# A change to a kernel

A Trainium2 kernel in Tile for eight cores. Each change is traced through the code before it is run; then its result is given, and at the end why.

## The kernel

This version passes the check below. Parts that the changes do not touch are left out, as marked.

~~~python
import numpy as np
import ml_dtypes
import concourse.bass as bass
from concourse import mybir
F32 = mybir.dt.float32
F16 = mybir.dt.float16
BF = mybir.dt.bfloat16
I16 = mybir.dt.int16
U32 = mybir.dt.uint32
ALU = mybir.AluOpType
ACT = mybir.ActivationFunctionType
AX = mybir.AxisListType
EPS = 1e-5
IF_ENG = (mybir.EngineType.PE, mybir.EngineType.Activation, mybir.EngineType.DVE)
SQ = 6
def input_shard_spec():
    return {"L0_attn_x": (("core_a", "core_b", "hbm"), None, None)}
def _tables():
    p = np.arange(128)
    rho = p % 8
    eye = np.eye(128, dtype=np.float32)
    cols = []
# ... lines 23 to 27 left out
    cols.append(np.tile(np.arange(8, dtype=np.float32), (128, 1)))
# ... lines 29 to 33 left out
    J = np.zeros((96, 8, 8, 32), np.float32)
# ... lines 35 to 49 left out
    J = J.reshape(96, 4, 2, 8, 32).transpose(0, 1, 3, 2, 4)
    JJ = np.concatenate([J.reshape(96, 2048), Jc.reshape(96, 256), Jb.reshape(96, 512)], 1)
    r = np.arange(32)[:, None]
    bb = np.arange(64)[None, :]
    M = np.where(((bb <= r) | (bb >= 33 + r)) & (bb >= 1), 0.0, np.where(bb < 32, -8192.0, 8192.0))
    Q1 = np.concatenate([Q1, np.tile(M[:, None, :], (1, 8, 1)).reshape(32, 512).astype(np.float32)], 1)
    early = np.concatenate([eye.astype(b), np.ascontiguousarray(c32.astype(np.float32)).view(b)], 1)
    return np.ascontiguousarray(early), JJ.astype(b), Q1.astype(b)
def kernel(tc, ins, outs):
# ... lines 59 to 72 left out
    ):
        def A_(shape, dt, name):
            return pA.tile(shape, dt, name=name, tag="A")
        def B_(shape, dt, name):
            return pB.tile(shape, dt, name=name, tag="B")
        def R_(shape, dt, name):
            return pR.tile(shape, dt, name=name, tag="R")
        def C_(shape, dt, name):
            return pC.tile(shape, dt, name=name, tag="C")
        V, S, P, T = nc.vector, nc.scalar, nc.gpsimd, nc.tensor
        def W(shape, dt, name):
            return wp.tile(shape, dt, name=name)
        ones = W([128, 256], BF, "ones")
# ... lines 86 to 126 left out
        S.copy(out=eye16[:], in_=eye)
        e32t = W([128, 128], F32, "e32t")
        S.copy(out=e32t[:], in_=eye)
# ... lines 130 to 139 left out
        lom = c32[:, o + 37:o + 39]
# ... lines 141 to 189 left out
        for _ in range(13):
# ... lines 191 to 195 left out
        V.tensor_copy(out=xT[:], in_=pt[:])
# ... lines 197 to 203 left out
        V.tensor_copy(out=wvT[:], in_=pt[:])
# ... lines 205 to 209 left out
        def rot_steps():
# ... lines 211 to 217 left out
            gnT = wk.tile([128, 3, 128], BF, name="gnT", tag="gnT")
# ... lines 219 to 222 left out
            for k in range(6, 1, -1):
                gk = wk.tile([128, 3, 128], F16, name="gk", tag="gk")
# ... lines 225 to 230 left out
                if k > 2:
                    w16 = wk.tile([128, 3, 128], F16, name="ew", tag="ew")
# ... lines 233 to 235 left out
            ex = wk.tile([128, 3, 128], F32, name="ex", tag="ex")
            V.tensor_add(ex[:], pe[:], ga[:])
            yield
            for s in range(SQ + 1):
                e16 = wk.tile([128, 3, 128], F16, name="e16", tag="ew")
# ... lines 241 to 244 left out
                eT = wk.tile([128, 3, 128], F16, name="eT", tag="gk")
# ... lines 246 to 251 left out
                ex2 = wk.tile([128, 3, 128], F32, name="ex", tag="ex")
# ... lines 253 to 258 left out
            f32_ = wk.tile([128, 128], F32, name="f32_", tag="df")
            P.tensor_add(f32_[:], ex[:, 0], ex[:, 1])
            f2 = wk.tile([128, 128], F32, name="f2", tag="xnp")
            V.tensor_add(f2[:], f32_[:], pe[:])
            f16_ = wk.tile([128, 128], F16, name="f16_", tag="ew")
# ... lines 264 to 266 left out
            fT = wk.tile([128, 128], F16, name="fT", tag="gk")
# ... lines 268 to 271 left out
            f3 = wk.tile([128, 128], F32, name="f3", tag="df")
# ... lines 273 to 289 left out
        for r in range(4):
            T.transpose(pt[:, r], kwn[:, r], eye)
        S.copy(out=kwT[:].rearrange("c h b -> c (h b)"), in_=pt[:].rearrange("c a b -> c (a b)"))
        kwd = W([128, 8, 64], F16, "kwd")
        V.memset(kwd[:, :, 0:1], 0.0)
# ... lines 295 to 303 left out
        def prep_pk(t):
            pk = (A_ if t == 0 else B_)([128, 8, 33], F32, "pk")
            for qi in range(16):
                q = 16 * t + qi
                T.matmul(pk[:], lhsT=xm[:, q], rhs=kwT[:, :, 31 - q:64 - q], start=(qi == 0), stop=False)
            T.matmul(pk[:], lhsT=q1[:, 128 * t:128 * t + 128], rhs=kbn[:], start=False, stop=True)
            S.copy(out=ka[:, t], in_=pk[:])
            V.tensor_copy(out=kab[:, t], in_=pk[:, :, 0::32])
            V.tensor_sub(dk[:, t], ka[:, t, :, 1:33], ka[:, t, :, 0:32])
        fr = W([128, 2, 8], F32, "fr")
        V.tensor_scalar(out=fr[:], in0=th0[:], scalar1=7.5, scalar2=8.5, op0=ALU.mult, op1=ALU.add)
        vv = W([128, 2, 4, 8], F32, "vv")
        V.reciprocal(out=vv[:, :, 0, :], in_=fr[:])
        t15 = W([128, 2, 8], F32, "t15")
        V.tensor_scalar(out=t15[:], in0=th1[:], scalar1=-1.0, scalar2=15.5, op0=ALU.mult, op1=ALU.add)
        for t in range(2):
            V.scalar_tensor_tensor(out=vv[:, t, 1, :], in0=vv[:, t, 0, :], scalar=nlc[:, t:t + 1], in1=t15[:, t, :], op0=ALU.mult, op1=ALU.add)
        V.scalar_tensor_tensor(out=vv[:, :, 2, :], in0=vv[:, :, 0, :], scalar=rho, in1=vv[:, :, 1, :], op0=ALU.mult, op1=ALU.add)
        t16 = W([128, 2, 8], F32, "t16")
        V.tensor_scalar(out=t16[:], in0=t15[:], scalar1=0.5 - 2.0 ** -18, scalar2=None, op0=ALU.add)
        V.scalar_tensor_tensor(out=vv[:, :, 3, :], in0=vv[:, :, 0, :], scalar=-256.0, in1=t16[:], op0=ALU.mult, op1=ALU.add)
        ss = W([128, 2, 4, 3, 8], BF, "ss")
        r1 = W([128, 2, 4, 8], F32, "r1")
        V.tensor_copy(out=ss[:, :, :, 0, :], in_=vv[:])
        V.tensor_sub(r1[:], vv[:], ss[:, :, :, 0, :])
        V.tensor_copy(out=ss[:, :, :, 1, :], in_=r1[:])
# ... lines 330 to 332 left out
        def rstep(n=1):
            for _ in range(n):
                next(rs_it, None)
        def prep_xo():
            for k in range(2):
                for hh in range(2):
                    px = A_([128, 512], F32, "px")
                    T.matmul(px[:], lhsT=xTr[:, 4 * k:4 * k + 4, :].rearrange("c s p -> c (s p)"), rhs=owx[:, 4 * hh:4 * hh + 4, :], start=True, stop=True)
                    S.copy(out=xo[:, k, 4 * hh:4 * hh + 4].rearrange("p a b -> p (a b)"), in_=px[:])
            nc.sync.dma_start(out=xoE[0:8, :], in_=xo[0:1, 0])
            nc.sync.dma_start(out=xoE[8:16, :], in_=xo[127:128, 1])
# ... lines 344 to 346 left out
        for t in range(2):
            T.transpose(pt[:, 128 * t:128 * t + 128], ss[:, t].rearrange("p a b c -> p (a b c)"), eye)
        S.copy(out=sT[:], in_=pt[:])
        fb = W([128, 2, 8, 64], F16, "fb")
        P.tensor_copy(out=fb[:], in_=fr[:].unsqueeze(3).to_broadcast([128, 2, 8, 64]))
        pt = B_([128, 128], BF, "pt")
        T.transpose(pt[:], own[:], eye)
        owT = W([128, 128], BF, "owT")
        S.copy(out=owT[:], in_=pt[:])
        owx = W([128, 8, 128], BF, "owx")
        xTr = W([128, 8, 32], BF, "xTr")
        S.copy(out=xTr[:], in_=xT[:].rearrange("c (p s) -> c s p", s=8))
        P.tensor_mul(owx[:], owT[:].unsqueeze(1).to_broadcast([128, 8, 128]), mhd.unsqueeze(2).to_broadcast([128, 8, 128]))
        rstep()
        kbf = W([32, 8, 64], F16, "kbf")
# ... lines 362 to 364 left out
        V.tensor_scalar(out=fl[:, 0:16], in0=fr[:].rearrange("p t h -> p (t h)"), scalar1=2.0, scalar2=None, op0=ALU.is_lt)
        V.tensor_reduce(out=fl[:, 16:17], in_=fl[:, 0:16], axis=AX.X, op=ALU.max)
        pf = B_([1, 1], F32, "pfl")
        T.matmul(pf[:], lhsT=fl[:, 16:17], rhs=ones[:, 0:1], start=True, stop=True)
        fli = W([1, 1], mybir.dt.int32, "fli")
        V.tensor_copy(out=fli[:], in_=pf[:])
# ... lines 371 to 373 left out
        V.tensor_copy(out=u2[:, :, 0, :], in_=vv[:, :, 1, :])
        V.scalar_tensor_tensor(out=u2[:, :, 1, :], in0=vv[:, :, 0, :], scalar=255.0, in1=vv[:, :, 1, :], op0=ALU.mult, op1=ALU.add)
        n2 = W([128, 2, 2, 8], I16, "n2")
        S.activation(n2[:], u2[:], ACT.Relu)
        n2f = W([128, 2, 2, 8], F32, "n2f")
        V.tensor_scalar(out=n2f[:], in0=n2[:], scalar1=31.0, scalar2=None, op0=ALU.min)
        e2 = W([128, 2, 2, 8], F32, "e2")
        V.tensor_sub(e2[:], n2f[:], u2[:])
        cnt = W([128, 2, 2, 8], F32, "cnt")
        V.scalar_tensor_tensor(out=cnt[:, :, 0, :], in0=e2[:, :, 0, :], scalar=0.0, in1=n2f[:, :, 0, :], op0=ALU.is_lt, op1=ALU.add)
        V.scalar_tensor_tensor(out=cnt[:, :, 1, :], in0=e2[:, :, 1, :], scalar=0.0, in1=n2f[:, :, 1, :], op0=ALU.is_le, op1=ALU.add)
        V.tensor_scalar(out=cnt[:, :, 1, :], in0=cnt[:, :, 1, :], scalar1=-1.0, scalar2=32.0, op0=ALU.mult, op1=ALU.add)
        keep = W([128, 2, 2, 8], F32, "keep")
        V.tensor_scalar(out=keep[:, :, 0, :], in0=e2[:, :, 0, :], scalar1=0.0, scalar2=None, op0=ALU.is_ge)
        V.tensor_scalar(out=keep[:, :, 1, :], in0=e2[:, :, 1, :], scalar1=0.0, scalar2=None, op0=ALU.is_le)
        def prep_nd(t):
            pu = B_([128, 256], F32, "puc")
            T.matmul(pu[:], lhsT=sT[:, 128 * t:128 * t + 128], rhs=jt[:, 2048:2304], start=True, stop=True)
            ncx = wk.tile([128, 256], I16, name="ncx", tag="nt")
            S.activation(ncx[:], pu[:], ACT.Relu)
            ec = wk.tile([128, 256], F16, name="ec", tag="ee")
            V.scalar_tensor_tensor(out=ec[:], in0=ncx[:], scalar=31.0, in1=pu[:], op0=ALU.min, op1=ALU.subtract)
            V.scalar_tensor_tensor(out=ndk[:, t].rearrange("p a b -> p (a b)"), in0=ec[:], scalar=0.0,
                                   in1=dk[:, t].rearrange("p a b -> p (a b)"), op0=ALU.is_lt, op1=ALU.mult)
        def prep_edge(t):
            ts_ = slice(128 * t, 128 * t + 128)
            cn = A_([128, 512], F32, "cn")
            T.matmul(cn[:], lhsT=sT[:, ts_], rhs=jt[:, 2304:2816], start=True, stop=False)
            T.matmul(cn[:], lhsT=q1[:, ts_], rhs=q1[:, 256:768], start=False, stop=True)
            ci = wk.tile([128, 512], I16, name="ci", tag="nt")
            civ = ci[:].rearrange("p (h e b) -> p h e b", h=8, e=2)
            cnv = cn[:].rearrange("p (h e b) -> p h e b", h=8, e=2)
            S.activation(civ[:, :, 0, :], cnv[:, :, 0, :], ACT.Relu)
            S.activation(civ[:, :, 1, :], cnv[:, :, 1, :], ACT.Relu, scale=-1.0, bias=c32t)
            kd = A_([128, 8, 64], F32, "kd")
            T.matmul(kd[:], lhsT=q1[:, ts_], rhs=kbf[:], start=True, stop=False)
            T.matmul(kd[:], lhsT=xT[:, ts_], rhs=kwd[:], start=False, stop=True)
            pr = wk.tile([128, 512], F32, name="pr", tag="pr")
            V.scalar_tensor_tensor(out=pr[:], in0=ci[:], scalar=32.0, in1=kd[:].rearrange("p a b -> p (a b)"), op0=ALU.min, op1=ALU.mult)
            V.tensor_reduce(out=red[:, t], in_=pr[:].rearrange("p (h e b) -> p h e b", h=8, e=2), axis=AX.X, op=ALU.add)
            tm = wk.tile([128, 2, 8], F32, name="tm", tag="tm")
            V.tensor_mul(tm[:, 0], cnt[:, t, 0], kab[:, t, :, 0])
# ... lines 416 to 421 left out
        def stage_edge(t, zp):
            T.matmul(zp, lhsT=edT[:, 128 * t:128 * t + 128], rhs=xoE[:], start=False, stop=True, skip_group_check=True)
        def ln_stats(xr, both):
            st = wk.tile([128, 6], F32, name="st", tag="st")
            mv = wk.tile([128, 2], F32, name="mv", tag="mv")
            V.bn_stats(out=st[:], in_=xr)
            V.bn_aggr(out=mv[:], in_=st[:])
            n = 2 if both else 1
            pv = wk.tile([128, 2], F32, name="pv", tag="pv")
            V.tensor_scalar(out=pv[:, 0:1], in0=mv[:, 1:2], scalar1=EPS, scalar2=None, op0=ALU.add)
            if both:
                V.tensor_scalar(out=pv[:, 1:2], in0=mv[:, 1:2], scalar1=1.0 + EPS, scalar2=EPS * EPS, op0=ALU.mult, op1=ALU.add)
            rs = wk.tile([128, 2], F32, name="rs", tag="rs")
            P.tensor_tensor(out=rs[:, 0:n], in0=pv[:, 0:n], in1=mhalf[:, 0:n], op=ALU.pow)
# ... lines 436 to 439 left out
        def stage_u(t, k):
            ts_ = slice(128 * t, 128 * t + 128)
            uu = []
            for bb in range(2):
                b = 2 * k + bb
                u_ = A_([128, 512], F32, "uu")
                T.matmul(u_[:], lhsT=sT[:, ts_], rhs=jt[:, 512 * b:512 * b + 512], start=True, stop=True)
                uu.append(u_)
            return uu
        def stage_wb(t, k, bb, nd, ww):
            for s2 in range(2):
                s = 4 * k + 2 * bb + s2
                wv = ww[:].rearrange("p (h s q) -> p h s q", h=8, s=2)[:, :, s2, :]
                T.matmul(wv, lhsT=eye16[:], rhs=ka[:, t, :, 0:32], start=True, stop=False)
                T.matmul(wv, lhsT=(dle[:, s] if s < 7 else eye16[:]), rhs=dk[:, t], start=False, stop=False)
                T.matmul(wv, lhsT=deq[:, s], rhs=nd, start=False, stop=True)
        def stage_mat(t, k, uu=None):
            ts_ = slice(128 * t, 128 * t + 128)
            am = wk.tile([128, 8, 4, 32], F16, name="am", tag="am")
            if uu is None:
                uu = stage_u(t, k)
            ww = [A_([128, 512], F32, "ww") for _ in range(2)]
            for bb in range(2):
                stage_wb(t, k, bb, ndk[:, t], ww[bb])
            nt = wk.tile([128, 1024], I16, name="nt", tag="nt")
            w16 = wk.tile([128, 1024], F16, name="w16", tag="w16")
            ee = wk.tile([128, 1024], F16, name="ee", tag="ee")
            for bb in range(2):
                sb = slice(512 * bb, 512 * bb + 512)
                S.activation(nt[:, sb], uu[bb][:], ACT.Relu)
                V.scalar_tensor_tensor(out=ee[:, sb], in0=nt[:, sb], scalar=31.0, in1=uu[bb][:], op0=ALU.min, op1=ALU.subtract)
            for bb in range(2):
                S.copy(out=w16[:, 512 * bb:512 * bb + 512], in_=ww[bb][:])
            ea = ee
            V.tensor_scalar(out=ea[:].bitcast(I16), in0=ee[:].bitcast(I16), scalar1=0x7fff, scalar2=None, op0=ALU.bitwise_and)
            dd = wk.tile([128, 2, 512], F16, name="dd", tag="dd")
            V.tensor_mul(dd[:], ea[:].rearrange("p (b x) -> p b x", b=2), fb[:, t].rearrange("p a b -> p (a b)").unsqueeze(1).to_broadcast([128, 2, 512]))
            gg = dd[:].rearrange("p b x -> p (b x)")
            V.tensor_scalar(out=gg, in0=dd[:].rearrange("p b x -> p (b x)"), scalar1=1.0, scalar2=1.0, op0=ALU.min, op1=ALU.subtract)
            V.tensor_mul(am[:].rearrange("p h (b s) q -> p b h (s q)", b=2), gg.rearrange("p (b h x) -> p b h x", b=2, h=8),
                         w16[:].rearrange("p (b h x) -> p b h x", b=2, h=8))
            return am
        def stage_z(t, k, am, zp):
            ec_ = am[:, :, 0, 0] if k == 0 else am[:, :, 3, 31]
            V.tensor_mul(ec_, ec_, keep[:, t, k])
            aps = B_([128, 8, 128], F16, "aps")
            for h in range(8):
                T.transpose(aps[:, h], am[:, h].rearrange("p s q -> p (s q)"), eye16[:])
            aT = wk.tile([128, 8, 128], F16, name="aT", tag="aT")
            S.copy(out=aT[:].rearrange("p a b -> p (a b)"), in_=aps[:].rearrange("p a b -> p (a b)"))
            for h in range(8):
                T.matmul(zp, lhsT=aT[:, h], rhs=xo[:, k, h], start=(k == 0 and h == 0), stop=False, skip_group_check=True)
        def close_taps():
            rv = nc.values_load(fli[0:1, 0:1], min_val=0, max_val=128, engines=IF_ENG)
            with tc.If(rv > 0):
                for t in range(2):
                    ts_ = slice(128 * t, 128 * t + 128)
                    pk_ = ap_.tile([128, 1024], F16, name="sl0", tag="hs")
                    nd2 = pk_[:, 0:256].rearrange("p (h x) -> p h x", h=8)
# ... lines 499 to 501 left out
                    for k in range(2):
                        am = ap_.tile([128, 8, 4, 32], F16, name="sl1", tag="hs")
                        for bb in range(2):
                            b = 2 * k + bb
                            wk_ = ap_.tile([128, 1024], F16, name="sl2", tag="hs")
# ... lines 507 to 510 left out
                            S.activation(nt, uu[:], ACT.Relu)
                            V.scalar_tensor_tensor(out=ee, in0=nt, scalar=31.0, in1=uu[:], op0=ALU.min, op1=ALU.subtract)
                            V.tensor_scalar(out=ee.bitcast(I16), in0=ee.bitcast(I16), scalar1=0x7fff, scalar2=None, op0=ALU.bitwise_and)
                            V.scalar_tensor_tensor(out=dd, in0=ee, scalar=1.0, in1=fbt, op0=ALU.subtract, op1=ALU.mult)
                            V.tensor_scalar(out=dd, in0=dd, scalar1=1.0, scalar2=0.0, op0=ALU.add, op1=ALU.max)
                            V.scalar_tensor_tensor(out=dd, in0=uu[:], scalar=0.0, in1=dd, op0=ALU.is_ge, op1=ALU.mult)
                            V.scalar_tensor_tensor(out=dd, in0=uu[:], scalar=31.0, in1=dd, op0=ALU.is_le, op1=ALU.mult)
                            ww = R_([128, 512], F32, "ww2")
                            stage_wb(t, k, bb, nd2, ww)
                            V.scalar_tensor_tensor(out=am[:, :, 2 * bb:2 * bb + 2, :].rearrange("p h s q -> p h (s q)"),
                                                   in0=dd.rearrange("p (h x) -> p h x", h=8), scalar=-1.0,
                                                   in1=ww[:].rearrange("p (h x) -> p h x", h=8), op0=ALU.mult, op1=ALU.mult)
                        ec_ = am[:, :, 0, 0] if k == 0 else am[:, :, 3, 31]
                        kp = wk.tile([128, 8], F32, name="kp", tag="kp")
                        V.tensor_scalar(out=kp[:], in0=keep[:, t, k], scalar1=-1.0, scalar2=1.0, op0=ALU.mult, op1=ALU.add)
                        V.tensor_mul(ec_, ec_, kp[:])
                        aps = R_([128, 8, 128], F16, "aps2")
                        for h in range(8):
                            T.transpose(aps[:, h], am[:, h].rearrange("p s q -> p (s q)"), eye16[:])
                        aT = ap_.tile([128, 8, 128], F16, name="sl3", tag="hs")
                        S.copy(out=aT[:].rearrange("p a b -> p (a b)"), in_=aps[:].rearrange("p a b -> p (a b)"))
                        z2 = R_([128, 128], F32, "z2")
                        for h in range(8):
                            T.matmul(z2[:], lhsT=aT[:, h], rhs=xo[:, k, h], start=(h == 0), stop=(h == 7))
                        V.tensor_add(xres[:, t], xres[:, t], z2[:])
        def stage_ln(t, zp):
            X_ = R_ if t == 0 else B_
            ts_ = slice(128 * t, 128 * t + 128)
            xr = wk.tile([128, 128], F32, name="xr", tag="xr")
            V.tensor_add(xr[:], zp, xres[:, t])
            mv, rs = ln_stats(xr[:], True)
            xnp = wk.tile([128, 128], F32, name="xnp", tag="xnp")
            V.tensor_scalar(out=xnp[:], in0=xr[:], scalar1=mv[:, 0:1], scalar2=rs[:, 1:2], op0=ALU.subtract, op1=ALU.mult)
            pt = X_([128, 128], F32, "pt")
            T.transpose(pt[:], xnp[:], eye32)
            V.tensor_scalar(out=xn32[:, ts_], in0=pt[:], scalar1=lng32[:, 0:1], scalar2=lng32[:, 1:2], op0=ALU.mult, op1=ALU.add)
            S.activation(xn16[:, ts_], pt[:], ACT.Identity, scale=lng32[:, 0:1], bias=lng32[:, 1:2])
            V.tensor_scalar(out=x1[:, t], in0=xr[:], scalar1=mv[:, 0:1], scalar2=rs[:, 0:1], op0=ALU.subtract, op1=ALU.mult)
        wds = [W([128, 8], F32, "wd%d" % t) for t in range(2)]
        def gating(t, xT32, g32, gb, X_=None):
            pl = (X_ or B_)([128, 8], F32, "pl")
            lg = wk.tile([128, 8], F32, name="lg", tag="lg")
            T.matmul(pl[:], lhsT=xT32[:, 128 * t:128 * t + 128], rhs=g32[:], start=True, stop=True)
            if gb is not None:
                V.tensor_add(lg[:], pl[:], gb[:])
            else:
                V.tensor_copy(out=lg[:], in_=pl[:])
            m8 = wk.tile([128, 8], F32, name="m8", tag="m8")
            i8 = wk.tile([128, 8], U32, name="i8", tag="i8")
            V.max_with_indices(m8[:], i8[:], lg[:])
            i8f = wk.tile([128, 2], F32, name="i8f", tag="i8f")
            d = wk.tile([128, 1], F32, name="d", tag="d")
            V.tensor_sub(d[:], m8[:, 0:1], m8[:, 1:2])
            th = wk.tile([128, 1], F32, name="th", tag="th")
            S.activation(th[:], d[:], ACT.Tanh, scale=0.5)
            V.tensor_copy(out=i8f[:], in_=i8[:, 0:2])
            w12 = wk.tile([128, 2], F32, name="w12", tag="w12")
            V.tensor_scalar(out=w12[:, 0:1], in0=th[:], scalar1=0.5, scalar2=0.5, op0=ALU.mult, op1=ALU.add)
            V.tensor_scalar(out=w12[:, 1:2], in0=th[:], scalar1=-0.5, scalar2=0.5, op0=ALU.mult, op1=ALU.add)
            oh = wk.tile([128, 2, 8], F32, name="oh", tag="oh")
            for j in range(2):
# ... lines 572 to 575 left out
        def up0(t, e2):
            ts_ = slice(128 * t, 128 * t + 128)
            hs = ap_.tile([128, 2, 4, 128], F16, name="hs", tag="hs")
            for ee_ in range(2):
                ph = A_([128, 512], F32, "ph")
                e = 2 * e2 + ee_
                for k in range(4):
                    pv_ = ph[:, 128 * k:128 * k + 128]
                    T.matmul(pv_, lhsT=w1v[:, e, k, :], rhs=xn16[:, ts_], start=True, stop=False)
                    T.matmul(pv_, lhsT=b1v[:, e, k, :], rhs=ones[:, 0:128], start=False, stop=True)
                S.activation(hs[:, ee_].rearrange("p k q -> p (k q)"), ph[:], ACT.Gelu)
            return hs
        def accum(t, e, ps, init, macc):
            if e == 0 and init is None:
                V.tensor_scalar(out=macc, in0=ps, scalar1=wds[t][:, 0:1], scalar2=None, op0=ALU.mult)
            else:
                V.scalar_tensor_tensor(out=macc, in0=ps, scalar=wds[t][:, e:e + 1], in1=(init if e == 0 else macc), op0=ALU.mult, op1=ALU.add)
        macc = W([128, 2, 128], F32, "macc")
        def down0(t, e2, hs):
            pp = A_([128, 2, 128], F32, "dn")
            for ee_ in range(2):
                e = 2 * e2 + ee_
                ps = pp[:, ee_]
                for k in range(4):
                    T.matmul(ps, lhsT=hs[:, ee_, k], rhs=w2s[:, e, k], start=(k == 0), stop=False, skip_group_check=True)
                T.matmul(ps, lhsT=ones[:, 0:128], rhs=b2s[:, e], start=False, stop=True, skip_group_check=True)
            for ee_ in range(2):
                accum(t, 2 * e2 + ee_, pp[:, ee_], None, macc[:, t])
# ... lines 604 to 606 left out
        def abel(t):
            pa = B_([128, 128], F32, "pab")
            T.matmul(pa[:], lhsT=xn16[:, 128 * t:128 * t + 128], rhs=abw[:], start=True, stop=False)
            T.matmul(pa[:], lhsT=ones[:, 0:128], rhs=abb, start=False, stop=True)
            S.activation(ab[:, t], pa[:], ACT.Gelu)
            jk = wk.tile([128, 128], F32, name="jk", tag="jk")
            V.scalar_tensor_tensor(out=jk[:], in0=ab[:, t], scalar=1.0, in1=mwa[:], op0=ALU.mult, op1=ALU.mult, accum_out=sab[:, t:t + 1])
            V.scalar_tensor_tensor(out=xa[:, t], in0=x1[:, t], scalar=2.0, in1=ab[:, t], op0=ALU.mult, op1=ALU.add)
        x2 = W([128, 2, 128], F32, "x2")
        x2T = W([128, 2, 256], F16, "x2T")
        def mix(t):
            ts_ = slice(128 * t, 128 * t + 128)
            pt = B_([128, 128], F32, "pt")
            T.transpose(pt[:], macc[:, t], eye32)
            mT = wk.tile([128, 128], F32, name="mT", tag="oT")
            S.copy(out=mT[:], in_=pt[:])
            pn = B_([128, 129], F32, "pn")
            T.matmul(pn[:], lhsT=mT[:], rhs=rot[:], start=True, stop=True)
            sm = wk.tile([128, 1], F32, name="sm", tag="sm")
            V.tensor_add(sm[:], pn[:, 128:129], sab[:, t:t + 1])
            th = wk.tile([128, 1], F32, name="th", tag="th")
            S.activation(th[:], sm[:], ACT.Tanh, scale=0.5, bias=mixb32[:])
            if t == 1:
                S.activation(tl[:, 0:1], th[0:1, :], ACT.Exp)
            df = wk.tile([128, 128], F32, name="df", tag="df")
            V.tensor_sub(df[:], pn[:, 0:128], ab[:, t])
            g = wk.tile([128, 1], F32, name="g", tag="d")
            V.tensor_scalar(out=g[:], in0=th[:], scalar1=0.5, scalar2=0.5, op0=ALU.mult, op1=ALU.add)
            xr = wk.tile([128, 128], F32, name="xr", tag="xr")
            V.scalar_tensor_tensor(out=xr[:], in0=df[:], scalar=g[:], in1=xa[:, t], op0=ALU.mult, op1=ALU.add)
            mv, rs = ln_stats(xr[:], False)
            V.tensor_scalar(out=x2[:, t], in0=xr[:], scalar1=mv[:, 0:1], scalar2=rs[:, 0:1], op0=ALU.subtract, op1=ALU.mult)
            pt = B_([128, 128], F32, "pt")
            T.transpose(pt[:], x2[:, t], eye32)
            S.copy(out=x2T[:, 0, ts_], in_=pt[:])
            V.tensor_sub(x2T[:, 1, ts_], pt[:], x2T[:, 0, ts_])
        acc = C_([128, 2, 128], F32, "acc")
        uu00 = stage_u(0, 0)
# ... lines 645 to 649 left out
        prep_xo()
        prep_nd(1)
        rstep()
        m01 = stage_mat(0, 1)
        stage_z(0, 0, m00, zp0)
        rstep()
        m10 = stage_mat(1, 0)
        prep_edge(0)
        stage_z(0, 1, m01, zp0)
        stage_edge(0, zp0)
        rstep()
        zp1 = acc[:, 1]
        m11 = stage_mat(1, 1)
        prep_edge(1)
        close_taps()
        stage_ln(0, zp0)
        stage_z(1, 0, m10, zp1)
        rstep()
        gating(0, xn32, gate32, gateb, R_)
        stage_z(1, 1, m11, zp1)
        stage_edge(1, zp1)
        rstep()
        for c4 in range(4):
            P.memset(bz[:, 1408 * c4:1408 * c4 + 1408], 0.0)
        nc.sync.dma_start(out=b1s[0:1], in_=ins["L0_ffn_b1"][:, :].rearrange("(a e) f -> a e f", a=1))
        nc.sync.dma_start(out=abb[0:1, :], in_=ins["L0_ffn_abel_b"][:].rearrange("(a c) -> a c", a=1))
        nc.sync.dma_start(out=b2s[0:1], in_=ins["L0_ffn_b2"][:, :].rearrange("(a e) f -> a e f", a=1))
        nc.sync.dma_start(out=qvb[0:1, :], in_=ins["L1_attn_qkv_b"][256:384].rearrange("(a c) -> a c", a=1))
        nc.sync.dma_start(out=prb[0:1, :], in_=ins["L1_attn_proj_b"][:].rearrange("(a c) -> a c", a=1))
        qs = W([128, 4, 256], F16, "qs")
        qm = W([128, 4, 256], F16, "qm")
        ks = W([128, 4, 256], F16, "ks")
        va = W([128, 2, 16, 17], F16, "va")
        P.memset(va[:], 1.0)
        mx = W([128, 2, 4, 4, 32], F16, "mx")
        P.memset(mx[:], 0.0)
        x3 = W([128, 2, 128], F32, "x3")
        x3T16 = W([128, 256], F16, "x3T16")
        x3T32 = W([128, 256], F32, "x3T32")
        def qkv(t):
            ts_ = slice(128 * t, 128 * t + 128)
            hi = wk.tile([128, 1024], F16, name="hi", tag="g2")
            for r in (1, 0):
                pq = A_([128, 512], F32, "pq")
                for g in range(4):
                    o_ = pq[:, 128 * g:128 * g + 128]
                    for hl in range(2):
                        T.matmul(o_, lhsT=qkT[:, r, g], rhs=x2T[:, hl, ts_], start=(hl == 0), stop=False)
                    T.matmul(o_, lhsT=qkb[:, r, g], rhs=ones[:, 0:128], start=False, stop=True)
                S.copy(out=hi[:, 512 * r:512 * r + 512], in_=pq[:])
                V.scalar_tensor_tensor(out=(qs if r == 0 else ks)[:, :, ts_], in0=hi[:, 512 * r:512 * r + 512].rearrange("p (g q) -> p g q", g=4), scalar=lom[:, r:r + 1],
                                       in1=pq[:].rearrange("p (g q) -> p g q", g=4), op0=ALU.mult, op1=ALU.add)
            pv_ = B_([128, 128], F32, "pv")
            for hl in range(2):
                T.matmul(pv_[:], lhsT=x2T[:, hl, ts_], rhs=vwT[:], start=(hl == 0), stop=False)
            T.matmul(pv_[:], lhsT=ones[:, 0:128], rhs=qvb, start=False, stop=True)
            S.copy(out=va[:, t, :, 0:8], in_=pv_[:].rearrange("p (h d) -> p h d", h=16))
            V.tensor_sub(va[:, t, :, 8:16], pv_[:].rearrange("p (h d) -> p h d", h=16), va[:, t, :, 0:8])
        mxp = W([128, 2, 2, 4, 4], F16, "mxp")
        def rowmax_part(t, kt, pools):
            ts_ = slice(128 * t, 128 * t + 128)
            for i in range(4):
                sl = slice(32 * i, 32 * i + 32)
                psc = pools[i % len(pools)]([128, 4, 128], F32, "psc")
                for g in range(4):
                    T.matmul(psc[:, g], lhsT=qs[sl, g, ts_], rhs=ks[sl, g, 128 * kt:128 * kt + 128], start=True, stop=True)
                V.tensor_reduce(out=mxp[:, t, kt, :, i:i + 1], in_=psc[:], axis=AX.X, op=ALU.max, negate=True)
        def rowmax(t):
            ts_ = slice(128 * t, 128 * t + 128)
            V.tensor_tensor(out=mx[:, t, :, :, 24:25].rearrange("p g i o -> p g (i o)"), in0=mxp[:, t, 0], in1=mxp[:, t, 1], op=ALU.min)
            pm = B_([128, 4, 128], F16, "pm")
            for g in range(4):
                T.transpose(pm[:, g], mx[:, t, g].rearrange("p a b -> p (a b)"), eye16[:])
            V.tensor_add(qm[:, :, ts_], pm[:], qs[:, :, ts_])
        def att(t):
            ts_ = slice(128 * t, 128 * t + 128)
            po = (R_ if t == 0 else C_)([128, 16, 17], F32, "po")
            for i in range(4):
                sl = slice(32 * i, 32 * i + 32)
                pe_ = wk.tile([128, 4, 2, 128], F16, name="pex", tag="g2")
                for g2 in range(2):
                    pst = A_([128, 2, 2, 128], F32, "pst")
                    for gg in range(2):
                        g = 2 * g2 + gg
                        for kt in range(2):
                            T.matmul(pst[:, gg, kt], lhsT=ks[sl, g, 128 * kt:128 * kt + 128], rhs=qm[sl, g, ts_], start=True, stop=True)
                    S.activation(pe_[:, 2 * g2:2 * g2 + 2], pst[:], ACT.Exp, scale=float(1.0 / np.sqrt(np.float32(8.0))))
                for g in range(4):
                    h = 4 * g + i
                    for kt in range(2):
                        T.matmul(po[:, h, :], lhsT=pe_[:, g, kt], rhs=va[:, kt, h, :], start=(kt == 0), stop=(kt == 1))
            if t == 1:
                S.activation(tl[:, 0:1], pe_[0:1, 3, 1, 0:1], ACT.Silu)
            return po
        def proj(t, po):
            ts_ = slice(128 * t, 128 * t + 128)
            rc = wk.tile([128, 16, 1], F32, name="rc", tag="rc")
            V.reciprocal(out=rc[:], in_=po[:, :, 16:17])
            ol = wk.tile([128, 16, 8], F32, name="ol", tag="jk")
            V.tensor_copy(out=ol[:], in_=po[:, :, 8:16])
            V.tensor_add(ol[:], ol[:], po[:, :, 0:8])
            oo = wk.tile([128, 16, 8], F32, name="oo", tag="oo")
            V.tensor_mul(oo[:], ol[:], rc[:].to_broadcast([128, 16, 8]))
            pt = B_([128, 128], F32, "pt")
            T.transpose(pt[:], oo[:].rearrange("p h d -> p (h d)"), eye32)
            oT = wk.tile([128, 128], F32, name="oT", tag="oT")
            V.tensor_copy(out=oT[:], in_=pt[:])
            pp = B_([128, 128], F32, "pp")
            T.matmul(pp[:], lhsT=oT[:], rhs=prT[:], start=True, stop=False)
            T.matmul(pp[:], lhsT=ones[:, 0:128], rhs=prb, start=False, stop=True)
            xr = wk.tile([128, 128], F32, name="xr", tag="xr")
            V.tensor_add(xr[:], pp[:], x2[:, t])
            mv, rs = ln_stats(xr[:], False)
            V.tensor_scalar(out=x3[:, t], in0=xr[:], scalar1=mv[:, 0:1], scalar2=rs[:, 0:1], op0=ALU.subtract, op1=ALU.mult)
            pt = B_([128, 128], F32, "pt")
            T.transpose(pt[:], x3[:, t], eye32)
            V.tensor_copy(out=x3T32[:, ts_], in_=pt[:])
            S.copy(out=x3T16[:, ts_], in_=pt[:])
        m1v = m1s[:].rearrange("c e (p k) -> c e k p", k=2)
        m2v = m2s[:].rearrange("c e (p k) -> c e k p", k=2)
        def up1(t, e2):
            ts_ = slice(128 * t, 128 * t + 128)
            ph = A_([128, 512], F32, "ph1")
            pg = A_([128, 512], F32, "pg1")
            for m_, w_ in ((ph, m1v), (pg, m2v)):
                for ee_ in range(2):
                    e = 2 * e2 + ee_
                    for k in range(2):
                        o_ = 256 * ee_ + 128 * k
                        T.matmul(m_[:, o_:o_ + 128], lhsT=w_[:, e, k, :], rhs=x3T16[:, ts_], start=True, stop=True)
            sl_ = wk.tile([128, 512], F16, name="sl", tag="ee")
            S.activation(sl_[:], ph[:], ACT.Silu)
            sg = ap_.tile([128, 2, 2, 128], F16, name="sg", tag="hs")
            V.tensor_mul(sg[:].rearrange("p e k q -> p (e k q)"), pg[:], sl_[:])
            return sg
        def down1(t, e2, sg):
            pp = (C_ if e2 % 2 == 0 else R_)([128, 2, 128], F32, "dn")
            for ee_ in range(2):
                e = 2 * e2 + ee_
                ps = pp[:, ee_]
                for k in range(2):
                    T.matmul(ps, lhsT=sg[:, ee_, k], rhs=m3s[:, e, k], start=(k == 0), stop=(k == 1), skip_group_check=True)
            for ee_ in range(2):
                accum(t, 2 * e2 + ee_, pp[:, ee_], x3[:, t], macc[:, t])
        mine = W([128, 2, 128], BF, "mine")
        def fin(t):
            mv, rs = ln_stats(macc[:, t], False)
            V.tensor_scalar(out=mine[:, t], in0=macc[:, t], scalar1=mv[:, 0:1], scalar2=rs[:, 0:1], op0=ALU.subtract, op1=ALU.mult)
        h00 = up0(0, 0)
        abel(0)
        rstep()
        h01 = up0(0, 1)
        stage_ln(1, zp1)
        rstep()
        down0(0, 0, h00)
        h02 = up0(0, 2)
        rstep()
        gating(1, xn32, gate32, gateb)
        down0(0, 1, h01)
        rstep()
        h03 = up0(0, 3)
        down0(0, 2, h02)
        rstep(20)
        h10 = up0(1, 0)
        down0(0, 3, h03)
        abel(1)
        qkT = W([128, 2, 4, 128], BF, "qkT")
        P.memset(qkT[:], 0.0)
        vwT = W([128, 128], BF, "vwT")
        prT = W([128, 128], F32, "prT")
        pt = B_([128, 4, 128], BF, "pt")
        for r in range(3):
            T.transpose(pt[:, r], qkvn[:, r], eye)
        T.transpose(pt[:, 3], prn[:], eye)
        for r in range(2):
            for c3 in range(3):
                V.tensor_copy(out=qkT[:, r].rearrange("c g (i d) -> c g i d", i=4)[:, :, :, 8 * c3:8 * c3 + 8],
                              in_=pt[:, r].rearrange("c (g i d) -> c g i d", g=4, i=4))
        V.tensor_copy(out=vwT[:], in_=pt[:, 2])
        V.tensor_copy(out=prT[:], in_=pt[:, 3])
        qkb = W([128, 2, 4, 128], BF, "qkb")
        P.memset(qkb[:], 0.0)
        P.memset(qkb[0:1, 1].rearrange("c g (i d) -> c g i d", i=4)[:, :, :, 24:25], 1.0)
        for r in range(2):
            for c3 in range(3):
                P.tensor_copy(out=qkb[0:1, r].rearrange("c g (i d) -> c g i d", i=4)[:, :, :, 8 * c3:8 * c3 + 8],
                              in_=qkvb[:, 128 * r:128 * r + 128].rearrange("c (g i d) -> c g i d", g=4, i=4))
        h11 = up0(1, 1)
        mix(0)
        down0(1, 0, h10)
        h12 = up0(1, 2)
        down0(1, 1, h11)
        h13 = up0(1, 3)
        down0(1, 2, h12)
        down0(1, 3, h13)
        mix(1)
        qkv(0)
        rowmax_part(0, 0, [A_])
        qkv(1)
        rowmax_part(0, 1, [C_, B_, B_])
        rowmax(0)
        rowmax_part(1, 0, [C_, B_, B_])
        rowmax_part(1, 1, [C_, B_, B_])
        po0 = att(0)
        rowmax(1)
        proj(0, po0)
        po1 = att(1)
        gating(0, x3T32, wg32, None)
        proj(1, po1)
        g0 = up1(0, 0)
        g1 = up1(0, 1)
        down1(0, 0, g0)
        g2 = up1(0, 2)
        gating(1, x3T32, wg32, None)
        down1(0, 1, g1)
        g3 = up1(0, 3)
        down1(0, 2, g2)
        g10 = up1(1, 0)
        down1(0, 3, g3)
        g11 = up1(1, 1)
        every = [W([128, 8, 128], BF, "every%d" % t) for t in range(2)]
        with tc.collective(replica_groups=[list(range(8))], shared_outs=[every[0][:], every[1][:]], sems=2) as cc:
            recv = list(cc.sems)
            fin(0)
            cc.remote_dma_broadcast_einops(every[0][:], mine[:, 0], remote_sem=recv[0], repeat="R p f -> S p R f")
            cc.wait_inc(recv[0], 16, acquire=[every[0][:]])
            down1(1, 0, g10)
            g12 = up1(1, 2)
            down1(1, 1, g11)
            g13 = up1(1, 3)
            down1(1, 2, g12)
            down1(1, 3, g13)
            fin(1)
            cc.remote_dma_broadcast_einops(every[1][:], mine[:, 1], remote_sem=recv[1], repeat="R p f -> S p R f")
            cc.wait_inc(recv[1], 16, acquire=[every[1][:]])
        for t in range(2):
            eng = nc.sync if t == 0 else nc.scalar
            eng.dma_start(out=out[:, 128 * t:128 * t + 128].rearrange("r p c -> p r c"), in_=every[t][:])
~~~

## The check

Each version is built for the chip and then run in the instruction-level simulator with its race detector on. The run must end, and the outputs must be finite and agree with the reference within bounds. A version can fail by a data race, a semaphore race, a deadlock, NaN or inf, wrong values, a read of memory that it has not written, or a refusal by the build. The simulator fills memory that was never written with NaN and refuses most reads of bytes that still belong to an earlier tile. Tile gives a tile its slot at its first write; tiles of one tag take their slots in the order in which the code first writes them, while other ready work may be reordered; a deadlock over slots is found when the kernel is built. The race detector takes semaphore waits and drains, with what follows from them, as order. Queue order serves between TensorE's matmuls and transposes, except in the row-tile case below; on another engine it does not order a compute instruction's write after an earlier compute instruction's read, whatever the distance. It also counts as data races, when nothing orders them, two engines on one PSUM bank and 32-partition quadrant, reads included; two matmuls from different row tiles of one tiling mode into one bank and quadrant; and two Pool instructions in which different Q7 cores both read or both write the same 16 partitions, the cores being counted from each operand's start partition. A wait on an engine's compute instruction covers its earlier compute instructions. Most reads of SBUF or PSUM bytes last written under another tensor's name are refused, padding included.

## Change 1, to the kernel above

~~~diff
--- before.py
+++ after.py
@@ -692,13 +692,16 @@
             for r in (1, 0):
                 pq = A_([128, 512], F32, "pq")
                 for g in range(4):
-                    o_ = pq[:, 128 * g:128 * g + 128]
+                    T.matmul(pq[:, 128 * g:128 * g + 128], lhsT=qkb[:, r, g], rhs=ones[:, 0:128], start=True, stop=False, skip_group_check=True)
+                for g in range(4):
                     for hl in range(2):
-                        T.matmul(o_, lhsT=qkT[:, r, g], rhs=x2T[:, hl, ts_], start=(hl == 0), stop=False)
-                    T.matmul(o_, lhsT=qkb[:, r, g], rhs=ones[:, 0:128], start=False, stop=True)
-                S.copy(out=hi[:, 512 * r:512 * r + 512], in_=pq[:])
-                V.scalar_tensor_tensor(out=(qs if r == 0 else ks)[:, :, ts_], in0=hi[:, 512 * r:512 * r + 512].rearrange("p (g q) -> p g q", g=4), scalar=lom[:, r:r + 1],
-                                       in1=pq[:].rearrange("p (g q) -> p g q", g=4), op0=ALU.mult, op1=ALU.add)
+                        T.matmul(pq[:, 128 * g:128 * g + 128], lhsT=qkT[:, r, g], rhs=x2T[:, hl, ts_], start=False, stop=(hl == 1), skip_group_check=True)
+                for f0, f1 in (((0, 2), (2, 4)) if r == 1 else ((0, 4),)):
+                    fs = slice(128 * f0, 128 * f1)
+                    h_ = hi[:, 512 * r + 128 * f0:512 * r + 128 * f1]
+                    S.copy(out=h_, in_=pq[:, fs])
+                    V.scalar_tensor_tensor(out=(qs if r == 0 else ks)[:, f0:f1, ts_], in0=h_.rearrange("p (g q) -> p g q", q=128), scalar=lom[:, r:r + 1],
+                                           in1=pq[:, fs].rearrange("p (g q) -> p g q", q=128), op0=ALU.mult, op1=ALU.add)
             pv_ = B_([128, 128], F32, "pv")
             for hl in range(2):
                 T.matmul(pv_[:], lhsT=x2T[:, hl, ts_], rhs=vwT[:], start=(hl == 0), stop=False)
@@ -708,12 +711,15 @@
         mxp = W([128, 2, 2, 4, 4], F16, "mxp")
         def rowmax_part(t, kt, pools):
             ts_ = slice(128 * t, 128 * t + 128)
-            for i in range(4):
-                sl = slice(32 * i, 32 * i + 32)
-                psc = pools[i % len(pools)]([128, 4, 128], F32, "psc")
+            n = min(4, 2 * len(pools))
+            for i0 in range(0, 4, n):
+                pscs = [pools[(i0 + i) % len(pools)]([128, 4, 128], F32, "psc") for i in range(n)]
                 for g in range(4):
-                    T.matmul(psc[:, g], lhsT=qs[sl, g, ts_], rhs=ks[sl, g, 128 * kt:128 * kt + 128], start=True, stop=True)
-                V.tensor_reduce(out=mxp[:, t, kt, :, i:i + 1], in_=psc[:], axis=AX.X, op=ALU.max, negate=True)
+                    for i in range(n):
+                        sl = slice(32 * (i0 + i), 32 * (i0 + i) + 32)
+                        T.matmul(pscs[i][:, g], lhsT=qs[sl, g, ts_], rhs=ks[sl, g, 128 * kt:128 * kt + 128], start=True, stop=True)
+                for i in range(n):
+                    V.tensor_reduce(out=mxp[:, t, kt, :, i0 + i:i0 + i + 1], in_=pscs[i][:], axis=AX.X, op=ALU.max, negate=True)
         def rowmax(t):
             ts_ = slice(128 * t, 128 * t + 128)
             V.tensor_tensor(out=mx[:, t, :, :, 24:25].rearrange("p g i o -> p g (i o)"), in0=mxp[:, t, 0], in1=mxp[:, t, 1], op=ALU.min)
@@ -724,20 +730,24 @@
         def att(t):
             ts_ = slice(128 * t, 128 * t + 128)
             po = (R_ if t == 0 else C_)([128, 16, 17], F32, "po")
-            for i in range(4):
-                sl = slice(32 * i, 32 * i + 32)
-                pe_ = wk.tile([128, 4, 2, 128], F16, name="pex", tag="g2")
+            for i0 in (0, 2):
+                pes = [wk.tile([128, 4, 2, 128], F16, name="pex", tag="g2") for _ in range(2)]
                 for g2 in range(2):
-                    pst = A_([128, 2, 2, 128], F32, "pst")
+                    psts = [A_([128, 2, 2, 128], F32, "pst") for _ in range(2)]
                     for gg in range(2):
                         g = 2 * g2 + gg
                         for kt in range(2):
-                            T.matmul(pst[:, gg, kt], lhsT=ks[sl, g, 128 * kt:128 * kt + 128], rhs=qm[sl, g, ts_], start=True, stop=True)
-                    S.activation(pe_[:, 2 * g2:2 * g2 + 2], pst[:], ACT.Exp, scale=float(1.0 / np.sqrt(np.float32(8.0))))
-                for g in range(4):
-                    h = 4 * g + i
-                    for kt in range(2):
-                        T.matmul(po[:, h, :], lhsT=pe_[:, g, kt], rhs=va[:, kt, h, :], start=(kt == 0), stop=(kt == 1))
+                            for i in range(2):
+                                sl = slice(32 * (i0 + i), 32 * (i0 + i) + 32)
+                                T.matmul(psts[i][:, gg, kt], lhsT=ks[sl, g, 128 * kt:128 * kt + 128], rhs=qm[sl, g, ts_], start=True, stop=True)
+                    for i in range(2):
+                        S.activation(pes[i][:, 2 * g2:2 * g2 + 2], psts[i][:], ACT.Exp, scale=float(1.0 / np.sqrt(np.float32(8.0))))
+                    for i in range(2):
+                        for g in (2 * g2, 2 * g2 + 1):
+                            h = 4 * g + i0 + i
+                            for kt in range(2):
+                                T.matmul(po[:, h, :], lhsT=pes[i][:, g, kt], rhs=va[:, kt, h, :], start=(kt == 0), stop=(kt == 1))
+            pe_ = pes[1]
             if t == 1:
                 S.activation(tl[:, 0:1], pe_[0:1, 3, 1, 0:1], ACT.Silu)
             return po
@@ -746,8 +756,7 @@
             rc = wk.tile([128, 16, 1], F32, name="rc", tag="rc")
             V.reciprocal(out=rc[:], in_=po[:, :, 16:17])
             ol = wk.tile([128, 16, 8], F32, name="ol", tag="jk")
-            V.tensor_copy(out=ol[:], in_=po[:, :, 8:16])
-            V.tensor_add(ol[:], ol[:], po[:, :, 0:8])
+            V.tensor_reduce(out=ol[:].unsqueeze(3), in_=po[:, :, 0:16].rearrange("p h (l d) -> p h d l", l=2), axis=AX.X, op=ALU.add)
             oo = wk.tile([128, 16, 8], F32, name="oo", tag="oo")
             V.tensor_mul(oo[:], ol[:], rc[:].to_broadcast([128, 16, 8]))
             pt = B_([128, 128], F32, "pt")
@@ -780,7 +789,9 @@
             sl_ = wk.tile([128, 512], F16, name="sl", tag="ee")
             S.activation(sl_[:], ph[:], ACT.Silu)
             sg = ap_.tile([128, 2, 2, 128], F16, name="sg", tag="hs")
-            V.tensor_mul(sg[:].rearrange("p e k q -> p (e k q)"), pg[:], sl_[:])
+            ge_ = wk.tile([128, 512], F16, name="ge", tag="ge")
+            S.copy(out=ge_[:], in_=pg[:])
+            V.tensor_mul(sg[:].rearrange("p e k q -> p (e k q)"), ge_[:], sl_[:])
             return sg
         def down1(t, e2, sg):
             pp = (C_ if e2 % 2 == 0 else R_)([128, 2, 128], F32, "dn")
@@ -844,7 +855,7 @@
         down0(1, 3, h13)
         mix(1)
         qkv(0)
-        rowmax_part(0, 0, [A_])
+        rowmax_part(0, 0, [A_, A_])
         qkv(1)
         rowmax_part(0, 1, [C_, B_, B_])
         rowmax(0)
~~~

### Trace

1. The diff in order.
 - `qkv`: the bias matmuls move ahead of the products, every one with `start=True`. They share one `pq` bank (tag "A"). Evacuation for r=1 is split in halves.
 - `rowmax_part`: up to four `psc` tiles are open together, with row tiles interleaved in each g.
 - `att`: two `pex` tiles (tag "g2") and two `pst` tiles per step. The `po` matmuls move inside the g2 loop.
 - `proj`: copy plus add becomes one `tensor_reduce` over PSUM.
 - `up1`: a new `ge_` tile (tag "ge"), with a ScalarE copy of `pg`.
 - The first `rowmax_part` call gets `[A_, A_]`.

2. `qkv`, layout. `pq = A_([128, 512], F32, "pq")` is 2048 bytes per partition, so it fills exactly one bank. Slice g covers columns 128g to 128g+127. Each output has 128 partitions, so all four quadrants are written by every matmul.

3. `qkv`, written-bits by hand. Do the four bias groups survive one another? They are all opened before any is closed. The Trainium skill's PSUM page states that a first matmul of a group clears the bits, not the data, over the whole 2 KiB bank on the quadrants it writes, and then sets those of its own columns.
 - g=0 bias, `start=True`: bits set on 0-127.
 - g=1 bias, `start=True`: the whole bank cleared, then set on 128-255. The bits on 0-127 are now clear.
 - g=2 bias: only 256-383 set.
 - g=3 bias: only 384-511 set.
 Then come the products with `start=False`. For g=0, hl=0, columns 0-127 have clear bits, so the product overwrites the bias and sets the bits; hl=1 adds. g=1 and g=2 behave alike. For g=3 the bits are set, so hl=0 and hl=1 add onto the bias. The result is that `qkb` is kept for g=3 and lost for g=0, 1, 2, in both r and both t.

4. Could order rescue it? The matmuls write one tile in one bank and TensorE writes land in issue order. If each product pair instead followed its own bias directly, the bits would hold. The code, however, issues all four starts in a separate loop first, and same-bank accesses of one tile keep code order. `skip_group_check=True` changes no flag. The old form kept start, middle and stop of one g together, so later starts met only finished groups.

5. What was lost? `P.memset(qkb[0:1, 1]...[:, :, :, 24:25], 1.0)` places a constant 1 in lane 24 of each head's keys, and rows of `qkvb` fill lanes 0-23 of q and k. For g=0..2:
 - The query bias disappears. It adds bq·k to each score, which differs from key to key, so the softmax weights change wherever that bias is not zero.
 - The key bias disappears. Its part q·bk is the same for all keys, so softmax absorbs it.
 - Lane 24 of `ks` becomes 0, so the negated row maximum added into `qm` (`V.tensor_add(qm[:, :, ts_], pm[:], qs[:, :, ts_])`) has no effect. The exponent runs unshifted into an F16 tile. That cancels in the division unless an exponent passes about 11, where F16 would reach inf.
 Twelve of the sixteen heads (h = 4g+i for g<3) are affected. The bias is loaded from `ins["L1_attn_qkv_b"]`, so its values decide the size; they are not printed.

6. `qkv`, split evacuation. For r=1, f=(0,2): `h_` is 256 columns at offset 512, viewed as two g of 128, and `ks[:, 0:2, ts_]` matches. f=(2,4) starts at 768. For r=0 all 512 are taken once. The VectorE op reads `h_` from SBUF and `pq` from PSUM: one PSUM tensor input, which is legal. ScalarE's second copy and VectorE's first combination touch the same bank, and Tile serializes two engines on one bank within a tile.

7. `rowmax_part` with `[A_, A_]`: n=min(4,4)=4, four A tiles. With `[C_, B_, B_]`: n=min(4,6)=4, tiles C, B, B, C. If C has one slot (its count is left out), is that a cycle? The i=3, g=0 matmul needs the first C tile released, and that release waits for the reduce of i=0, which needs the i=0 matmuls for g=1..3. Those write their own tile and need nothing from i=3, so they are ready work that can be placed first; the reduce follows and the slot frees. No cycle appears. Row tiles i=0..3 write separate banks, and reuse of C stands behind a reduce.

8. `att`: row tiles i0 and i0+1 write `psts[0]` and `psts[1]`, different banks. `pes` entries are written by the Exp for g2=0, read by `po` matmuls for g=0,1, then again for 2,3; every element is written before its read. Each `po` head finishes kt=0 then kt=1 with no other start between, so its bits hold. `pe_ = pes[1]` at the end holds i=3, and index `[0:1, 3, 1, 0:1]` was written.

9. `proj`: `po[:, :, 0:16]` as "p h (l d) -> p h d l" gives [128,16,8,2]. The reduce over l adds column d and d+8 into `ol` [128,16,8,1], F32, the same sum as before. Reading PSUM with a step of 8 is slow, not illegal.

10. `up1`: `ge_` is [128,512] F16, 1 KiB per buffer. ScalarE writes all of it before the VectorE multiply reads it. Pool totals are left out, so no space sum can be formed. F16 rounding of `pg` is of the order the neighbouring F16 `sl_` already has.

11. Weighing. The only fault found is step 3, certain on every schedule: four starts in one bank leave written-bits for g=3 alone, so the first three groups lose their bias and their maximum lane. Nothing there orders wrongly or reads unwritten bytes, so neither race nor read refusal is expected. Finite but wrong attention outputs are the likely form; inf through unshifted F16 exponentials is the lesser one. A pass would need a query bias near zero and moderate scores.

Verdict before the run: it gives wrong values (chance of passing: 12 in 100).

### Result

The version produced NaN or inf.

~~~text
concourse.bass_interp.WorkerFailure: Worker process crashed during simulation: 1 (exit code 1), 2 (exit code 1), 3 (exit code 1), 4 (exit code 1), 5 (exit code 1), 6 (exit code 1), 7 (exit code 1), 8 (exit code 1)
Worker 1 raised bass_rust.NonfiniteError: dt.float32@pst_1751_set:[[512, 128], [1, 512]]_acted has 16 nonfinite elements, 0.0244140625%
(The other workers' errors are in this exception's `raised`, and on stderr.)
~~~

## Trying a fix

Steps 3 and 5 found it, the latter as the lesser outcome. Worker 1's `pst_1751` and `_acted` fit unshifted `ACT.Exp` results: 16 of 128 × 512 nonfinite is 0.0244140625%. One bank clear, by g=0's bias, must precede all groups; the other bias writes need clear bits.

~~~diff
--- before.py
+++ after.py
@@ -693,5 +693,5 @@
                 pq = A_([128, 512], F32, "pq")
                 for g in range(4):
-                    T.matmul(pq[:, 128 * g:128 * g + 128], lhsT=qkb[:, r, g], rhs=ones[:, 0:128], start=True, stop=False, skip_group_check=True)
+                    T.matmul(pq[:, 128 * g:128 * g + 128], lhsT=qkb[:, r, g], rhs=ones[:, 0:128], start=(g == 0), stop=False, skip_group_check=True)
                 for g in range(4):
                     for hl in range(2):
~~~

The g=0 bias clears the bank's bits once. The bias writes for g=1 to 3 meet clear bits, overwrite and set them, so all products add and lane 24 restores the shift. This rests on g=0 staying first. No tile or byte is added. The main risk is a fault in the interleaved `rowmax_part` or `att` that the early stop hid, though their banks and groups recount cleanly. Chance of passing: 84 in 100.

The patched version passed the check.

The pass confirms that with `start=(g == 0)` the build, the race detector and the output bounds all accept the change; the patched version was not run on a chip. The patch cures the fault and gives up nothing: the biases still precede the products. The cause credits step 5 with "the lesser outcome"; step 5 names the overflow condition, and step 11 ranks it as lesser.

## Why change 1 failed

The deciding rule is from the Trainium skill's PSUM page: a matmul with `start=True` clears the written-bits of the whole 2 KiB bank on the quadrants it writes, not only those of its own columns. Before the change the biases were safe because each g was started, summed and stopped before the next g started.

On a chip this is harm. The skill gives the clearing as measured on trn2, with wrong numbers and no error, so the biases and the shift would be lost there too. Whether inf appears there was not run.

The trace in hindsight. Steps 3 to 5 reached the cause. One clause of step 5, "That cancels in the division unless an exponent passes about 11", is too narrow: without the shift, a row whose exponents all lie below about -17 rounds to zero in F16, and the sum it is divided by is then zero. Step 11 went wrong in ranking "Finite but wrong attention outputs" above inf. It assumed moderate scores without evidence and ranked the output comparison ahead of an event met earlier.

The printed code argued the other way. `rowmax_part`, `rowmax` and lane 24 serve to keep the exponent in `ACT.Exp` near or below zero, and `pes` is F16. With a scale of about 0.354, a raw score near 31 is enough to overflow. The check also stops at a nonfinite value on the way, in `att`, before outputs are compared. The sizes of the scores are not printed, so inf could be made likely rather than certain.

Step 7's open question on the C slots did not stop the patched version, whose `rowmax_part` is as the change left it. No second fault showed.

To carry over. When several accumulation groups in different columns of one PSUM bank and quadrant are open together, only the first matmul issued there may carry `start=True`. The first matmul of each later group then finds its bits clear and overwrites. If the lost term feeds a softmax maximum shift, compare the unshifted exponent with the range of the output type before forecasting finite values.
